# A change to a kernel

A Trainium2 kernel in raw Bass. Each change is traced through the code before it is run; then its result is given, and at the end why.

## The inputs

From the reference program:

~~~python
kernel_name = 'mk_flamingo_gated_d2_seqx_r4_7be636'
~~~

The reference program's inputs, by name, type and shape:

~~~text
x: float32 [16, 112, 256]
ctx_1024: float32 [16, 375, 256]
mask_BxS2_ik0: int32 [16, 375]
g_xattn: float32 [2]
g_ffn: float32 [2]
L0_xattn_ln_t_g: float32 [256]
L0_xattn_ln_t_b: float32 [256]
L0_xattn_ln_a_g: float32 [256]
L0_xattn_ln_a_b: float32 [256]
L0_xattn_Wq: float32 [256, 256]
L0_xattn_bq: float32 [256]
L0_xattn_Wk: float32 [256, 256]
L0_xattn_bk: float32 [256]
L0_xattn_Wv: float32 [256, 256]
L0_xattn_bv: float32 [256]
L0_xattn_ln_p_g: float32 [256]
L0_xattn_ln_p_b: float32 [256]
L0_ffn_router_DE: float32 [256, 8]
L0_ffn_w1_eDF: float32 [8, 256, 704]
L0_ffn_w3_eDF: float32 [8, 256, 704]
L0_ffn_w2_eFD: float32 [8, 704, 256]
L0_ffn_ws1_DF: float32 [256, 704]
L0_ffn_ws3_DF: float32 [256, 704]
L0_ffn_ws2_FD: float32 [704, 256]
L1_xattn_w1_w: float32 [256, 256]
L1_xattn_w1_b: float32 [256]
L1_xattn_w2_w: float32 [256, 512]
L1_xattn_w2_b: float32 [256]
L1_ffn_Wr: float32 [256, 8]
L1_ffn_rb: float32 [8]
L1_ffn_W1: float32 [8, 256, 512]
L1_ffn_W2: float32 [8, 512, 256]
L1_ffn_W3: float32 [8, 256, 512]
L1_ffn_Ws1: float32 [256, 512]
L1_ffn_Ws2: float32 [512, 256]
L1_ffn_Ws3: float32 [256, 512]
~~~

## The kernel

This version passes the check below. Parts that the changes do not touch are left out, as marked.

~~~python
from contextlib import ExitStack
import concourse.bass as bass
from concourse import mybir
F32 = mybir.dt.float32
I32 = mybir.dt.int32
B16 = mybir.dt.bfloat16
ACT = mybir.ActivationFunctionType
ALU = mybir.AluOpType
AX_X = mybir.AxisListType.X
P = 128
NB, T, S, D = 16, 112, 375, 256
KD = D // P
SJ = 3
SR = S // SJ
SPLIT = 112
KV1 = 8
YR = 4
FR = 8
LOADS = ({3: 0, 6: 1, 9: 2, 12: 3}, {0: 0, 2: 1, 5: 2, 7: 3, 9: 4, 11: 5, 13: 6, 15: 7})
DRAIN = NB - 1
ROOT = ((0.703952253, 0.703952253 * 2.38924456), (0.5 * (1.0 + 3.2e-7), 1.5 * (1.0 + 3.2e-7)))
E = 8
SCALE = D ** -0.5
EPS = 1e-5
BIG = 3.0e38
GT = 4
GN = GT * T
FIRST, LAST = -4, NB + 5
VECTORS, SMALL = 6, 11
class Layer:
    def __init__(self, n, F, K, parts, by_dve):
        self.n, self.F, self.K = n, F, K
        self.FC = -(-F // P)
        self.parts, self.width = parts, P // parts
        self.tiles = -(-(NB * T * K // self.width + E - 1) // parts)
        self.steps = NB * T // self.width
        self.by_dve, self.by_act = range(1, by_dve + 1), range(by_dve + 1, parts)
        self.halves = -(-F // 512)
        self.FH = F // self.halves
        self.early = NB // GT - 1
        self.row = D + 1 - n
        self.loop_hi = 4 + (self.tiles - 4) // 4 * 4
    def half(self, c):
        return self.rows(c) <= P // 2
    def rows(self, c):
        return min(P, self.F - c * P)
LAYERS = (Layer(0, 704, 1, 1, 0), Layer(1, 512, 2, 4, 2))
class Arena:
    def __init__(self, *parts):
        self.parts = [[t, a, b] for t, a, b in parts]
    def take(self, *shape):
        n = 1
        for s in shape:
# ... lines 54 to 67 left out
class Count:
    def __init__(self, sem, start=0):
        self.sem, self.start = sem, start
    def at(self, value):
        return value + self.start if self.start else value
class Steps:
    def __init__(self, count):
        self.sem, self.n, self.base = count.sem if count else None, 0, 0
    def one(self):
        self.n += 1
        return 1
    def total(self):
        return self.n if isinstance(self.base, int) else self.base + self.n
def kv_slot(l, b):
    return b % 4 if l.n == 0 else (2, 3, 4, 0, 1, 5, 6, 7)[b % KV1]
def read_order(l):
    return (1, 2, 0, 3) if l.n == 0 else (1, 0, 2, 3)
def ups(l, g, c):
    return g * (l.FC - l.half(l.FC - 1)) + c + 1
def due(value):
    return not isinstance(value, int) or value > 0
def upto(value, most):
    return min(value, most) if isinstance(value, int) else value
def has(b, n=NB):
    return not isinstance(b, int) or 0 <= b < n
def tile_of(t, b):
    return t[0:T, bass.ds(b, 1), :].rearrange("p a d -> p (a d)")
def flamingo(nc, x, ctx, mask, g_xattn, g_ffn, ln_t_g, ln_t_b, ln_a_g, ln_a_b, Wq, bq, Wk, bk, Wv, bv, ln_p_g,
# ... lines 96 to 101 left out
    with stack:
        def sb(name, cols, dt=F32):
            return stack.enter_context(nc.sbuf_tensor(name, [P, cols], dt))
        def sem(name):
            return stack.enter_context(nc.semaphore(name))
        yg = [nc.dram_tensor(f"returned{l.n}", [NB * T * l.K + l.tiles * P, D], F32, kind="Internal").ap()
              for l in LAYERS]
        mask_rows = nc.dram_tensor("mask_rows", [NB, S], F32, kind="Internal").ap()
        xn_rows = [nc.dram_tensor(f"xn_rows{l.n}", [NB, T, l.row], F32, kind="Internal").ap() for l in LAYERS]
        WCOLS = LAYERS[0].F * 4 * E + LAYERS[0].FC * D * E
        W = sb("expert_weights", WCOLS)
        xs_t = sb("x_stream", NB * D)
        xnT_t = sb("xn_turned", KD * NB * T)
        R = sb("work", 7936)
        KT = sb("layer_constants", 1792)
        fixed = sb("fixed", 800)
        ints = sb("ints", 184, I32)
        ps = stack.enter_context(nc.psum_tensor("ps", [P, 8, 512], F32))
        xs = xs_t[:, :].rearrange("p (b d) -> p b d", b=NB)
        xnT = xnT_t[:, :].rearrange("p (k n) -> p k n", k=KD)
        def expert_views(l):
            n13 = E * 4 * l.F
            gu = W[:, 0:n13].rearrange("p (e m k f) -> p e m k f", e=E, m=2, k=KD)
            back = W[:, n13:n13 + E * l.FC * D].rearrange("p (e c d) -> p e c d", e=E, c=l.FC)
            return gu, back
# ... lines 127 to 133 left out
        before = f.take(T // 2).bitcast(B16)
# ... lines 135 to 150 left out
        token_w = f.take(NB, 2)
        tile_expert = ints[:, 0:120]
        slot_token, slot_dest = ints[:, 120:152], ints[:, 152:184]
        kept = {}
        def both_layers(name, l, total):
            if name not in kept:
                kept[name] = sem(name)
            return Count(kept[name], total * l.n)
        def one_layer(kind, name, l):
            return Count(sem(f"{kind}{l.n}_{name}"))
# ... lines 161 to 164 left out
        A, B = [], []
        for l in LAYERS:
# ... lines 167 to 280 left out
            m.ntile, m.cum, m.cum2 = sar.take(E), sar.take(E), sar.take(E)
            m.posf = sar.take(NB * l.K)
            m.tlf, m.pmf = sar.take(NB * l.K), sar.take(NB * l.K)
            m.found, m.parts = sar.take(l.tiles), sar.take(2 * l.tiles)
            m.slotf, m.second = sar.take(l.tiles), sar.take(l.tiles)
            m.tile_no, m.texp = sar.take(l.tiles * l.parts), sar.take(l.tiles * l.parts)
            m.padf, m.padz = sar.take(l.tiles), sar.take(l.tiles)
            m.pad_i = sar.take(l.tiles).bitcast(I32)
            m.colf = sar.take(P // 2).bitcast(B16)
            m.bank_no = sar.take(NB * l.K // 2).bitcast(B16)
            m.token_no = sar.take(1)
            m.tcmp = sar.take(l.tiles * l.parts, E)
            m.rev_i, m.thr_i, m.tile_i, m.bank_i, m.token_i = (sar.take(n).bitcast(I32)
                                                               for n in (E, l.steps, l.tiles * l.parts, NB * l.K, 1))
            m.col_i = m.tcmp.rearrange("p a b -> p (a b)")[:, 0:P].bitcast(I32)
            if l.n == 0:
                m.g = [R[:, 2688:2688 + l.row], *(KT[:, 448 + u * l.row:448 + (u + 1) * l.row] for u in range(3))]
# ... lines 298 to 322 left out
            m.late_done = one_layer("f", "late_done", l)
            m.weights_in = one_layer("f", "weights_in", l)
            m.shared_in = one_layer("f", "shared_in", l)
            m.back_in = one_layer("f", "back_in", l)
# ... lines 327 to 330 left out
            m.disp_pe = both_layers("f_disp_pe", l, 1)
            m.disp_ready = both_layers("f_disp_ready", l, 1)
            m.lk_ready = both_layers("f_lk_ready", l, 1)
            m.gate_ready = both_layers("f_gate_ready", l, 1)
            m.own_dve = one_layer("f", "own_dve", l)
            m.tab_ready = both_layers("f_tab_ready", l, 1)
            m.tab_done = both_layers("f_tab_done", l, 1)
# ... lines 338 to 400 left out
        DMAS = [3 + (l.F % P > 0) for l in LAYERS]
        def attention_left(eng, l):
            a = A[l.n]
            eng.wait_ge(a.final_read.sem, a.final_read.at(NB))
            eng.wait_ge(a.logits_ready.sem, a.logits_ready.at(NB))
            eng.wait_ge(a.xnT_ready.sem, a.xnT_ready.at(NB))
            if l.n == 0:
                eng.wait_ge(a.x_done.sem, a.x_done.at(NB))
            eng.wait_ge(a.xb_ready.sem, a.xb_ready.at(NB))
            for s in (a.rows_out0, a.rows_out1):
                eng.wait_ge(s.sem, s.at(16 * NB // 2))
        def loop(body):
            for i in range(FIRST, LAST):
                body(i, i % 4)
        def run_tiles(eng, l, body, first):
            for i in range(first, l.tiles + 1):
                body(i, i % 4)
# ... lines 418 to 436 left out
        def store(eng, j):
            eng.dma_start(out[j:j + 1].rearrange("a t d -> t (a d)"), tile_of(xs, j)).then_inc(B[1].out_done.sem, 16)
        block = stack.enter_context(nc.Block())
        @block.sync
        def _(sp):
            a = a0 = A[0]
            def x_load(lo, hi):
                sp.dma_start(xs[0:T, lo:hi], x[lo:hi].rearrange("b t d -> t b d")).then_inc(x_in[hi.bit_length() - 2], 16)
            def ctx_load(l, b):
                if not has(b):
# ... lines 447 to 460 left out
            def mask_load(l, b):
                if not has(b):
                    return
                a = A[l.n]
                if due(b - 1):
                    sp.wait_ge(a.max_ready.sem, a.max_ready.at(b - 1))
                row = mask_rows[bass.ds(b, 1), :].rearrange("a s -> (a s)")
                mask_in = (a.mask_in0, a.mask_in1)
                sp.dma_start(a.mask_add[0:T, b % 2], row.partition_broadcast(T)).then_inc(mask_in[b % 2].sem, 16)
            def y_load(b):
                if not has(b):
                    return
                a = A[1]
                if due(b + 1 - YR):
                    sp.wait_ge(a.x2_done.sem, a.x2_done.at(b + 1 - YR))
                sp.dma_start(a.y[0:T, b % YR], yg[0][bass.ds(b * T, T), :]).then_inc(a.y_in[b % YR].sem, 16)
# ... lines 477 to 512 left out
            def experts(l):
                a, m = A[l.n], B[l.n]
                load_shared(sp, l)
                if l.n == 0:
                    for e in range(4, E - 1):
                        load_expert(sp, l, 4 * e, m.weights_in)
                if l.n == 0:
                    sp.wait_ge(m.slots_ready.sem, m.slots_ready.at(1))
# ... lines 521 to 535 left out
            def fin_load(j):
                if j >= NB:
                    return
                if j >= FR:
                    sp.wait_ge(m.fin_ready.sem, m.fin_ready.at(j - FR + 1))
                src = yg[1][0:2 * NB * T, :].rearrange("(k n) d -> n k d", k=2)[j * T:(j + 1) * T]
                sp.dma_start(m.fin[0:T, j % FR], src).then_inc(m.fin_in[j % FR].sem, 16)
# ... lines 543 to 553 left out
        def _(act):
            a0 = A[0]
            for r, v in enumerate((ln_t_b, ln_a_b, bq, bk, ln_t_g, ln_a_g)):
                act.dma_start(a0.vrow[r:r + 1], v.unsqueeze(0)).then_inc(vectors_in, 16)
            def setup(l):
                a = A[l.n]
# ... lines 560 to 587 left out
            def attention(l):
                a = A[l.n]
                def body(i, u):
                    e = LOADS[l.n].get(i, E)
                    if e < E:
                        load_expert(act, l, 4 * e, B[l.n].weights_in)
                    b = i + 2
                    if has(b):
# ... lines 596 to 690 left out
            def gates(l):
                m = B[l.n]
                act.wait_ge(m.lk_ready.sem, m.lk_ready.at(1))
                nc.scalar.activation(token_w[0:T].rearrange("p b k -> p k b")[:, 0:l.K], m.lw[0:T, 0:l.K], ACT.Sigmoid
                                     ).then_inc(m.gate_ready.sem, 1)
                if l.n == 0:
                    act.wait_ge(m.gate_ready.sem, m.gate_ready.at(1))
                    act.dma_start(xn_rows[0][:, :, D:D + 1].rearrange("b t a -> t b a"), token_w[0:T, :, 0:1],
                                  allow_slow_non_contiguous=True).then_inc(m.gates_stored.sem, 16)
            def shared(l, late=False):
                a, m = A[l.n], B[l.n]
                def group(g):
                    for c in range(l.FC):
                        n = g * l.FC + c
                        r = l.rows(c)
                        act.wait_ge(m.gate_done.sem, m.gate_done.at(n + 1))
                        if due(n - 1):
                            act.wait_ge(m.mid_ready.sem, m.mid_ready.at(n - 1))
                        nc.scalar.activation(m.silu_s[c % 2][0:r], ps[0:r, c % 2, 0:GN], ACT.Silu
                                             ).then_inc(m.silu_ready.sem, 1)
                        if g == 1:
                            if l.half(c):
                                up = ps[r:2 * r, c % 2, 0:GN]
                            else:
                                act.wait_ge(m.up_done.sem, m.up_done.at(ups(l, g, c)))
                                up = ps[0:r, 2 + c % 2, 0:GN]
                            nc.scalar.copy(m.midT_s[0:r, c], up).then_inc(m.up_copied.sem, 1)
                        if g == 1 and c == 0:
                            gates(l)
                        if (g, c) == (2, 2) and l.by_act:
                            act.wait_ge(m.slots_ready.sem, m.slots_ready.at(1))
                            copy_half(l, 0, 0)
                            copy_half(l, 0, 1)
                if late:
                    act.wait_ge(m.shared_done.sem, m.shared_done.at(l.early))
                    group(NB // GT - 1)
                    return
                act.wait_ge(a.cross_done.sem, a.cross_done.at(NB))
                act.wait_ge(a.final_done.sem, a.final_done.at(NB))
                for g in range(1, l.early):
                    group(g)
            def copy_half(l, i, half):
                m = B[l.n]
                if not l.by_act or i >= l.tiles:
                    return
                done = (m.rgate_done, m.rup_done)[half]
                copied = (m.gate_copied_a, m.up_copied_a)[half]
                if i:
                    act.wait_ge(done.sem, done.at(i))
                for c in l.by_act:
                    e = act.value_load(tile_expert[0:1, bass.ds(i * l.parts + c, 1)], min_val=0, max_val=E - 1)
                    nc.scalar.copy(m.copy_gu[c - 1][:, half].rearrange("p k f -> p (k f)"),
                                   wgu[l.n][:, bass.ds(e, 1), half].rearrange("p a k f -> p (a k f)")
                                   ).then_inc(copied.sem, 1)
            def copy_back(l, i):
                m = B[l.n]
                if not l.by_act or i >= l.tiles:
                    return
                if i:
                    act.wait_ge(m.rout_done.sem, m.rout_done.at(i))
                for c in l.by_act:
                    e = act.value_load(tile_expert[0:1, bass.ds(i * l.parts + c, 1)], min_val=0, max_val=E - 1)
                    nc.scalar.copy(m.copy_back[c - 1].rearrange("p c d -> p (c d)"),
                                   wback[l.n][:, bass.ds(e, 1)].rearrange("p a c d -> p (a c d)")
                                   ).then_inc(m.back_copied_a.sem, 1)
# ... lines 756 to 761 left out
                def turn(i, u):
                    if has(i, l.tiles):
                        act.wait_ge(m.gturn_done.sem, m.gturn_done.at(i + 1))
                        nc.scalar.copy(m.gT[:, u % 2], ps[:, 2 if i < 2 else 4, 0:KD * P].rearrange("p (k t) -> p k t", k=KD)
                                       ).then_inc(m.gT_ready.sem, 1)
# ... lines 767 to 808 left out
        def _(pe):
# ... lines 810 to 1003 left out
            def both(l, g, c, bank):
                m = B[l.n]
                r = l.rows(c)
                for k in range(KD):
                    ins = mm(ps[0:2 * r, bank, 0:GN], m.ws_mix[:, k], xnT[:, k, g * GN:(g + 1) * GN],
                             start=(k == 0), stop=(k == KD - 1))
                ins.then_inc(m.gate_done.sem, 1)
            def ranks(l):
                m = B[l.n]
                pe.wait_ge(m.disp_sel.sem, m.disp_sel.at(1))
                sel = m.both[0:T].rearrange("p b e -> p (b e)")
                mm(ps[0:T, 1, 0:NB * E], before[0:T], sel, start=True, stop=True)
                mm(ps[0:T, 3, 0:NB * E], ones_b[0:T], sel, start=True, stop=True).then_inc(m.disp_pe.sem, 1)
            def table(l):
                m = B[l.n]
                pe.wait_ge(m.mid_ready.sem, m.mid_ready.at(2 * l.FC + 1))
                pe.wait_ge(m.tab_ready.sem, m.tab_ready.at(1))
                for j in range(NB * l.K):
                    ins = mm(ps[:, 2, 0:2 * l.tiles], m.ohc[0:T, j], m.tab[0:T, j], start=(j == 0),
                             stop=(j == NB * l.K - 1))
                ins.then_inc(m.tab_done.sem, 1)
            def back(l, g, c):
                a, m = A[l.n], B[l.n]
                if c == 0 and g == 0:
                    pe.wait_ge(a.crossT_ready.sem, a.crossT_ready.at(NB))
                    pe.wait_ge(a.final_read.sem, a.final_read.at(NB))
                    pe.wait_ge(m.back_in.sem, m.back_in.at(16 * (DMAS[l.n] - 2)))
                if c == 0 and g:
                    pe.wait_ge(m.shared_read.sem, m.shared_read.at(GT * g))
# ... lines 1033 to 1085 left out
            def routed_read(l):
                m = B[l.n]
                pe.wait_ge(m.rsilu_ready.sem, m.rsilu_ready.at(l.tiles * l.halves))
                pe.wait_ge(m.rmid_ready.sem, m.rmid_ready.at(l.tiles * l.halves))
# ... lines 1090 to 1110 left out
            def routed(l):
# ... lines 1112 to 1115 left out
                def turn(i, u):
                    if has(i, l.tiles):
                        u = u % 4
                        pe.wait_ge(g_in[u].sem, g_in[u].at(16 * (i // 4 + 1)
                                                      if isinstance(i, int) else 4 * (i - u) + 16))
                        if due(i):
                            pe.wait_ge(m.gT_ready.sem, m.gT_ready.at(i))
                        bank = 2 if i < 2 else 4
                        for k in range(KD):
                            ins = nc.tensor.transpose(ps[:, bank, k * P:(k + 1) * P], m.g[u][:, k * P:(k + 1) * P], ident)
                        ins.then_inc(m.gturn_done.sem, 1)
                def half_copied(i, half):
                    nd, na = len(l.by_dve), len(l.by_act)
                    by_d, by_a = ((m.gate_copied_d, m.gate_copied_a), (m.up_copied_d, m.up_copied_a))[half]
                    pe.wait_ge(by_d.sem, by_d.at((i + 1) * nd))
                    if na:
                        pe.wait_ge(by_a.sem, by_a.at((i + 1) * na))
                def body(i, u):
# ... lines 1134 to 1169 left out
                    if has(i - 1, l.tiles):
# ... lines 1171 to 1185 left out
                        for c in range(l.FC):
                            for q in range(l.parts):
# ... lines 1188 to 1190 left out
                                else:
                                    w = wback[l.n][:, bass.ds(e, 1), c, :].rearrange("p a d -> p (a d)")
                                ins = mm(ps[lo:hi, 7, 0:D], m.midT[:, c, lo:hi], w, start=(c == 0), stop=(c == l.FC - 1))
                        ins.then_inc(m.rout_done.sem, 1)
                    if has(i, l.tiles):
# ... lines 1196 to 1213 left out
                back(l, g, l.FC - 2)
                pe.wait_ge(m.weights_in.sem, m.weights_in.at(16 * DMAS[l.n] * (E - 1 + l.n)))
                if l.n == 0:
                    pe.wait_ge(m.late_in.sem, m.late_in.at(16 * DMAS[0]))
                run_tiles(pe, l, body, 0)
            setup(LAYERS[0])
# ... lines 1220 to 1225 left out
        def _(dve):
# ... lines 1227 to 1231 left out
            def masks(a):
                dve.wait_ge(a.mask_all.sem, a.mask_all.at(16))
                v_.tensor_scalar(a.mask_f[0:NB].rearrange("b (j p) -> b j p", j=SJ),
                                 a.mask_i[0:NB].rearrange("b (p j) -> b j p", j=SJ),
                                 0.0, -BIG, ALU.is_equal, ALU.mult).then_inc(a.mask_sum.sem, 1)
            def weights_before(a):
                dve.wait_ge(vectors_ready, 1)
                dve.wait_ge(ident_ready, 5)
                dve.wait_ge(a.setup_pe.sem, a.setup_pe.at(2))
                v_.tensor_tensor(bq_c, bq_c, ps[:, 4, 0:2], ALU.add).then_inc(bias_own, 1)
                v_.tensor_tensor(bk_c, bk_c, ps[:, 4, 2:4], ALU.add).then_inc(bias_own, 1)
                dve.wait_ge(bias_own, 2)
                v_.tensor_tensor(bqbk, bq_c, bk_c, ALU.mult)
                for k in range(KD):
                    ins = v_.tensor_scalar(a.bvec[:, k], ones, ba_c[:, k:k + 1], None, ALU.mult)
                ins.then_inc(a.setup_dve.sem, 1)
            def weights_after(a):
                dve.wait_ge(small_in, 16 * SMALL)
                dve.wait_ge(tanh_ready, 1)
                v_.tensor_scalar(a.gp, a.gp, tanh_g[:, 0:1], None, ALU.mult)
                v_.tensor_scalar(a.bp, a.bp, tanh_g[:, 0:1], None, ALU.mult).then_inc(a.setup_dve.sem, 1)
                dve.wait_ge(wv_in, 16)
                dve.wait_ge(a.setup_pe.sem, a.setup_pe.at(5))
                v_.tensor_tensor(a.vbias[0:T], a.vbias[0:T], ps[0:T, 5, 0:D], ALU.add)
                for k in range(KD):
                    ins = v_.tensor_scalar(a.Wv[:, k], a.Wv[:, k], ga_c[:, k:k + 1], None, ALU.mult)
                ins.then_inc(a.setup_dve.sem, 1)
                dve.wait_ge(a.setup_dve.sem, a.setup_dve.at(3))
            def attention(l):
                a = A[l.n]
                own, chain = Steps(a.dve_own), Steps(a.dve_chain)
                tanh_a = tanh_g[0:T, l.n:l.n + 1]
                lo = 4
                def body(i, u):
# ... lines 1266 to 1274 left out
                    def newton(n):
                        if not roots or l.n == 0:
                            return
                        dve.wait_ge(chain.sem, chain.total())
                        if n % 3 == 0:
                            v_.scalar_tensor_tensor(newt, guess, -ROOT[n // 3][0], guess, ALU.mult, ALU.mult
                                                    ).then_inc(chain.sem, chain.one())
                        elif n % 3 == 1:
                            v_.tensor_tensor(newt, newt, uvar, ALU.mult).then_inc(chain.sem, chain.one())
                        else:
                            v_.scalar_tensor_tensor(rstd[:, w1, :] if n == 5 else guess, newt, ROOT[n // 3][1], guess,
                                                    ALU.add, ALU.mult).then_inc(chain.sem, chain.one())
                    newton(0)
                    b, v = i, u
                    if has(b):
                        dve.wait_ge(a.scores_done.sem, a.scores_done.at(b + 1))
                        if l.n == 1:
                            v_.tensor_reduce(smax[0:T], ps[0:T, 4, 0:S], AX_X, ALU.max).then_inc(own.sem, own.one())
                        else:
                            mask_in = (a.mask_in0, a.mask_in1)[v % 2]
# ... lines 1295 to 1307 left out
                    if has(b):
                        dve.wait_ge(own.sem, own.total())
                        v_.tensor_scalar(nbias[0:T, v:v + 1], smax[0:T], -SCALE, None, ALU.mult
                                         ).then_inc(a.max_ready.sem, 1)
                    b, v = i + 4, u
# ... lines 1313 to 1391 left out
                    if l.n == 0:
                        v_.tensor_scalar(uvar[:, 0:5], mv[:, w, 0:5, 1], EPS, None, ALU.add
                                         ).then_inc(own.sem, own.one())
                        v_.tensor_scalar(uvar[:, 5:6], mv[:, w, 5:6, 1], 1.0 + EPS, EPS * EPS, ALU.mult,
                                         ALU.add).then_inc(own.sem, own.one())
                    else:
                        v_.tensor_scalar(uvar, mv[:, w, :, 1], EPS, None, ALU.add).then_inc(own.sem, own.one())
                    dve.wait_ge(own.sem, own.total())
                    ins = v_.tensor_scalar(guess.bitcast(I32), uvar.bitcast(I32), -0.5, float(0x5f1ffff9), ALU.mult, ALU.add)
                    if l.n == 0:
                        ins.then_inc(a.guess_ready.sem, 1)
                    else:
                        ins.then_inc(chain.sem, chain.one())
                def late_shared(i):
                    for c in ((0, 1), (2,), (3, 4, 5))[i - FIRST] if i - FIRST < 3 else ():
                        middle(LAYERS[0], NB // GT - 1, c)
                    if i == FIRST + 2:
                        results(LAYERS[0], NB // GT - 1)
                def final(b, v):
# ... lines 1411 to 1417 left out
                    else:
                        v_.tensor_scalar(rinv[0:T, v:v + 1], rinv[0:T, v:v + 1], tanh_a, None, ALU.mult
                                         ).then_inc(own.sem, own.one())
                        dve.wait_ge(own.sem, own.total())
# ... lines 1422 to 1424 left out
                def tail(i, u):
                    b = i + 2
                    if l.n == 1 and has(b):
                        dve.wait_ge(a.xpart_done.sem, a.xpart_done.at(b + 1))
                        dve.wait_ge(a.xb_ready.sem, a.xb_ready.at(b + 1))
                        v_.scalar_tensor_tensor(tile_of(xs, b), ps[0:T, 7, D:2 * D], tanh_a, tile_of(xs, b), ALU.mult,
                                                ALU.add).then_inc(a.xpart_read.sem, 1)
                loop(body)
            def results(l, g):
                m = B[l.n]
                tanh_f = tanh_g[0:T, 2 + l.n:3 + l.n]
                if g < l.early:
                    dve.wait_ge(m.shared_done.sem, m.shared_done.at(g + 1))
                for j in (read_order(l) if g == l.early - 1 else range(GT)):
                    xt = tile_of(xs, g * GT + j)
                    if g >= l.early:
                        dve.wait_ge(m.late_done.sem, m.late_done.at(j + 1))
                    v_.scalar_tensor_tensor(xt, ps[0:T, 4 + j, 0:D], tanh_f, xt, ALU.mult, ALU.add
                                            ).then_inc(m.shared_read.sem, 1)
            def middle(l, g, c):
                m = B[l.n]
                n = g * l.FC + c
                r = l.rows(c)
                dve.wait_ge(m.silu_ready.sem, m.silu_ready.at(n + 1))
                if (g, c) == (2, 0):
                    dve.wait_ge(m.shared_done.sem, m.shared_done.at(2))
                if not l.half(c):
                    dve.wait_ge(m.up_done.sem, m.up_done.at(ups(l, g, c)))
                up = ps[r:2 * r, c % 2, 0:GN] if l.half(c) else ps[0:r, 2 + c % 2, 0:GN]
                v_.tensor_tensor(m.midT_s[0:r, c], m.silu_s[c % 2][0:r], up, ALU.mult
                                 ).then_inc(m.mid_ready.sem, 1)
            def dispatch(l):
                a, m = A[l.n], B[l.n]
                own = Steps(m.own_dve)
                attention_left(dve, l)
                def be(v):
                    return v[0:T].rearrange("p b e -> p (b e)")
                def over_e(v):
                    return v.unsqueeze(2).to_broadcast([T, NB, E])
                def over_b(v):
                    return v.unsqueeze(1).to_broadcast([T, NB, E])
                (v_.tensor_tensor(m.sel[0:T], logits[0:T], over_b(rb_bc[0:T]), ALU.add) if l.n else
                v_.tensor_copy(m.sel[0:T], logits[0:T])).then_inc(own.sem, own.one())
                dve.wait_ge(own.sem, own.total())
                for k in range(l.K):
                    oh = (m.oh0, m.oh1)[k]
                    v_.tensor_reduce(m.mx[0:T], m.sel[0:T], AX_X, ALU.max).then_inc(own.sem, own.one())
                    dve.wait_ge(own.sem, own.total())
                    v_.tensor_tensor(m.eq[0:T], m.sel[0:T], over_e(m.mx[0:T]), ALU.is_equal
# ... lines 1474 to 1479 left out
                    dve.wait_ge(own.sem, own.total())
                    v_.tensor_reduce(m.mx[0:T], m.eq[0:T], AX_X, ALU.max).then_inc(own.sem, own.one())
                    dve.wait_ge(own.sem, own.total())
                    v_.tensor_tensor(oh[0:T], m.eq[0:T], over_e(m.mx[0:T]), ALU.is_equal).then_inc(own.sem, own.one())
# ... lines 1484 to 1488 left out
                    dve.wait_ge(own.sem, own.total())
                    v_.tensor_reduce(m.lk[0:T, k], m.acc[0:T], AX_X, ALU.add).then_inc(own.sem, own.one())
                    dve.wait_ge(own.sem, own.total())
                if l.K == 1:
# ... lines 1493 to 1498 left out
                v_.tensor_copy(m.thr[0:T], m.thr_i[0:T]).then_inc(own.sem, own.one())
                v_.tensor_copy(m.tile_no[0:T], m.tile_i[0:T]).then_inc(own.sem, own.one())
                v_.tensor_copy(m.bank_no[0:T], m.bank_i[0:T]).then_inc(own.sem, own.one())
                v_.tensor_copy(m.token_no[0:T], m.token_i[0:T]).then_inc(own.sem, own.one())
# ... lines 1503 to 1522 left out
                results(l, 0)
                count = src[0:T, NB - 1].unsqueeze(2).to_broadcast([T, E, l.steps])
                v_.tensor_tensor(m.cmp[0:T], count, m.thr[0:T].unsqueeze(1).to_broadcast([T, E, l.steps]),
                                 ALU.is_gt).then_inc(own.sem, own.one())
                dve.wait_ge(own.sem, own.total())
                v_.tensor_reduce(m.ntile[0:T], m.cmp[0:T], AX_X, ALU.add).then_inc(own.sem, own.one())
                dve.wait_ge(own.sem, own.total())
                v_.tensor_copy(m.cum[0:T], m.ntile[0:T]).then_inc(own.sem, own.one())
                dve.wait_ge(own.sem, own.total())
                c1, c2 = m.cum, m.cum2
                d = 1
                while d < E:
                    v_.tensor_copy(c2[0:T, 0:d], c1[0:T, 0:d]).then_inc(own.sem, own.one())
                    v_.tensor_tensor(c2[0:T, d:E], c1[0:T, d:E], c1[0:T, 0:E - d], ALU.add).then_inc(own.sem, own.one())
                    dve.wait_ge(own.sem, own.total())
                    c1, c2 = c2, c1
                    d *= 2
                v_.tensor_tensor(c2[0:T], c1[0:T], m.ntile[0:T], ALU.subtract).then_inc(own.sem, own.one())
                dve.wait_ge(own.sem, own.total())
                v_.tensor_scalar(c2[0:T], c2[0:T], float(l.width), None, ALU.mult).then_inc(own.sem, own.one())
                dve.wait_ge(own.sem, own.total())
                v_.tensor_tensor(dst[0:T], src[0:T], tot, ALU.subtract).then_inc(own.sem, own.one())
                dve.wait_ge(own.sem, own.total())
                v_.tensor_tensor(src[0:T], dst[0:T], m.rank[0:T], ALU.add).then_inc(own.sem, own.one())
                dve.wait_ge(own.sem, own.total())
                v_.tensor_tensor(dst[0:T], src[0:T], over_b(c2[0:T]), ALU.add).then_inc(own.sem, own.one())
                dve.wait_ge(own.sem, own.total())
                for k in range(l.K):
                    oh = (m.oh0, m.oh1)[k]
                    v_.tensor_tensor(m.eq[0:T], oh[0:T], dst[0:T], ALU.mult).then_inc(own.sem, own.one())
                    dve.wait_ge(own.sem, own.total())
                    v_.tensor_reduce(m.posf[0:T].rearrange("p (b k) -> p b k", k=l.K)[:, :, k], m.eq[0:T], AX_X, ALU.add
                                     ).then_inc(own.sem, own.one())
                    dve.wait_ge(own.sem, own.total())
                nt = l.tiles * l.parts
                v_.tensor_tensor(m.tcmp[0:T], m.tile_no[0:T].unsqueeze(2).to_broadcast([T, nt, E]),
                                 c1[0:T].unsqueeze(1).to_broadcast([T, nt, E]), ALU.is_ge).then_inc(own.sem, own.one())
                dve.wait_ge(own.sem, own.total())
                v_.tensor_reduce(m.texp[0:T], m.tcmp[0:T], AX_X, ALU.add).then_inc(own.sem, own.one())
                dve.wait_ge(own.sem, own.total())
                v_.tensor_scalar(tile_expert[0:T, 0:nt], m.texp[0:T], float(E - 1), None, ALU.min
                                 ).then_inc(m.disp_ready.sem, 1)
                n = NB * l.K
                def per_slot(v, w):
                    return v.unsqueeze(2).to_broadcast([T, n, w])
                def per_row(v, w):
                    return v.unsqueeze(1).to_broadcast([T, n, w])
                v_.tensor_scalar(m.padz[0:T], m.tile_no[0:T, 0:l.tiles], 1.0, float(P), ALU.add, ALU.mult).then_inc(own.sem, own.one())
                dve.wait_ge(own.sem, own.total())
                hi, lo = m.tab[0:T, :, 0:l.tiles], m.tab[0:T, :, l.tiles:2 * l.tiles]
                v_.tensor_tensor(hi, per_slot(m.posf[0:T], l.tiles), per_row(m.padz[0:T], l.tiles), ALU.is_ge
                                 ).then_inc(own.sem, own.one())
                dve.wait_ge(own.sem, own.total())
                v_.tensor_reduce(m.tlf[0:T], hi, AX_X, ALU.add).then_inc(own.sem, own.one())
                dve.wait_ge(own.sem, own.total())
                v_.scalar_tensor_tensor(m.pmf[0:T], m.tlf[0:T], -float(P), m.posf[0:T], ALU.mult, ALU.add
                                        ).then_inc(own.sem, own.one())
                v_.tensor_tensor(lo, per_slot(m.tlf[0:T], l.tiles), per_row(m.tile_no[0:T, 0:l.tiles], l.tiles), ALU.is_equal
                                 ).then_inc(own.sem, own.one())
                dve.wait_ge(own.sem, own.total())
                v_.tensor_tensor(hi, lo, per_slot(m.bank_no[0:T], l.tiles), ALU.mult).then_inc(own.sem, own.one())
                dve.wait_ge(own.sem, own.total())
                v_.tensor_scalar(lo, lo, m.token_no[0:T], None, ALU.mult).then_inc(own.sem, own.one())
                for j in range(n):
                    v_.tensor_scalar(m.ohc[0:T, j], m.colf[0:T], m.pmf[0:T, j:j + 1], None, ALU.is_equal
                                     ).then_inc(own.sem, own.one())
                dve.wait_ge(own.sem, own.total())
                dve.nop(nofuse=True).then_inc(m.tab_ready.sem, 1)
                m.dve_steps = own.n
            def found(l):
                m = B[l.n]
                dve.wait_ge(m.tab_done.sem, m.tab_done.at(1))
                v_.tensor_copy(m.parts, ps[:, 2, 0:2 * l.tiles]).then_inc(m.tab_read.sem, 1)
                dve.wait_ge(m.tab_read.sem, m.tab_read.at(1))
                dve.nop(nofuse=True)
                v_.scalar_tensor_tensor(m.found, m.parts[:, 0:l.tiles], float(T), m.parts[:, l.tiles:2 * l.tiles], ALU.mult,
                                        ALU.add).then_inc(m.tab_read.sem, 1)
            def slots(l):
                m = B[l.n]
                own = Steps(m.own_dve)
                own.n = m.dve_steps
                dve.wait_ge(m.tab_read.sem, m.tab_read.at(2))
                dve.nop(nofuse=True)
                found = m.found
                v_.scalar_tensor_tensor(m.padz, found, 0.0, m.padf, ALU.is_equal, ALU.mult).then_inc(own.sem, own.one())
                if l.n == 0:
                    v_.tensor_scalar(slot_token[:, 0:l.tiles], found, -1.0, 0.0, ALU.add, ALU.max
                                     ).then_inc(own.sem, own.one())
                else:
                    v_.tensor_scalar(m.slotf, found, -1.0, 0.0, ALU.add, ALU.max).then_inc(own.sem, own.one())
                dve.wait_ge(own.sem, own.total())
                if l.n == 1:
                    v_.tensor_scalar(m.second, m.slotf, float(NB * T), -float(NB * T), ALU.is_ge, ALU.mult
                                     ).then_inc(own.sem, own.one())
                    dve.wait_ge(own.sem, own.total())
                    v_.tensor_tensor(slot_token[:, 0:l.tiles], m.slotf, m.second, ALU.add).then_inc(own.sem, own.one())
                v_.scalar_tensor_tensor(slot_dest[:, 0:l.tiles], found, -1.0, m.padz, ALU.add, ALU.add
                                        ).then_inc(m.dest_done.sem, 1)
                dve.wait_ge(own.sem, own.total())
                dve.wait_ge(m.dest_done.sem, m.dest_done.at(1))
                dve.nop(nofuse=True).then_inc(m.slots_ready.sem, 1)
            def shared(l):
                for g in range(2, l.early):
                    for c in range(l.FC):
                        middle(l, g, c)
                        if c == 0:
                            results(l, g - 1)
                        if (g, c) == (2, 1):
                            found(l)
                            slots(l)
                            copy_half(l, 0, 0)
                            copy_half(l, 0, 1)
            def copy_half(l, i, half):
                m = B[l.n]
                if not l.by_dve or i >= l.tiles:
                    return
                done = (m.rgate_done, m.rup_done)[half]
                copied = (m.gate_copied_d, m.up_copied_d)[half]
                if i:
                    dve.wait_ge(done.sem, done.at(i))
                for c in l.by_dve:
                    e = dve.value_load(tile_expert[0:1, bass.ds(i * l.parts + c, 1)], min_val=0, max_val=E - 1)
                    v_.tensor_copy(m.copy_gu[c - 1][:, half].rearrange("p k f -> p (k f)"),
                                   wgu[l.n][:, bass.ds(e, 1), half].rearrange("p a k f -> p (a k f)")
                                   ).then_inc(copied.sem, 1)
            def copy_back(l, i):
                m = B[l.n]
                if not l.by_dve or i >= l.tiles:
                    return
                if i:
                    dve.wait_ge(m.rout_done.sem, m.rout_done.at(i))
                for c in l.by_dve:
                    e = dve.value_load(tile_expert[0:1, bass.ds(i * l.parts + c, 1)], min_val=0, max_val=E - 1)
                    v_.tensor_copy(m.copy_back[c - 1].rearrange("p c d -> p (c d)"),
                                   wback[l.n][:, bass.ds(e, 1)].rearrange("p a c d -> p (a c d)")
                                   ).then_inc(m.back_copied_d.sem, 1)
            def routed(l):
                m = B[l.n]
                copy_back(l, 0)
                def out(i, u):
                    if has(i, l.tiles):
                        u = u % 4
                        dve.wait_ge(m.rout_done.sem, m.rout_done.at(i + 1))
                        if not isinstance(i, int) or i >= 2:
                            yscat = (m.yscat0, m.yscat1, m.yscat2, m.yscat3)[(u - 2) % 4]
                            j = i - 2
                            dve.wait_ge(yscat.sem, yscat.at(16 * (j // 4 + 1)
                                                          if isinstance(j, int) else 4 * (j - (u - 2) % 4) + 16))
                        v_.tensor_copy(m.yo[:, u % 2], ps[:, 7, 0:D]).then_inc(m.y_ready.sem, 1)
# ... lines 1672 to 1709 left out
            l, m = LAYERS[1], B[1]
            own = Steps(Count(dve_last))
            dve.wait_ge(m.gate_ready.sem, m.gate_ready.at(1))
            v_.tensor_scalar(token_w[0:T], token_w[0:T], tanh_g[0:T, 3:4], None, ALU.mult).then_inc(own.sem, own.one())
            dve.wait_ge(own.sem, own.total())
            for j in range(0, NB, 2):
# ... lines 1716 to 1730 left out
        def _(pool):
# ... lines 1732 to 1754 left out
            def attention(l):
                a = A[l.n]
                def roots(i):
                    own = Steps(a.root_own)
                    own.n = 7 * (i - FIRST - 1)
                    pool.wait_ge(a.guess_ready.sem, a.guess_ready.at(i - FIRST))
# ... lines 1761 to 1790 left out
            def middle(l, g, c, copied):
                m = B[l.n]
                r = l.rows(c)
                pool.wait_ge(m.silu_ready.sem, m.silu_ready.at(g * l.FC + c + 1))
                pool.wait_ge(m.up_copied.sem, m.up_copied.at(copied + c + 1))
                g_.tensor_tensor(m.midT_s[0:r, c], m.silu_s[c % 2][0:r], m.midT_s[0:r, c], ALU.mult
                                 ).then_inc(m.mid_ready.sem, 1)
# ... lines 1798 to 1816 left out
            def routed(l):
# ... lines 1818 to 1821 left out
                def gather(i):
# ... lines 1823 to 1826 left out
                    if i >= 4:
# ... lines 1828 to 1830 left out
                        pool.nop(nofuse=True)
                    g_.indirect_dma_start(out=m.g[i % 4], out_offset=None, in_=rows,
                                          in_offset=bass.IndirectOffsetOnAxis(ap=slot_token[:, i:i + 1], axis=0)
                                          ).then_inc(g_in[i % 4].sem, 16)
                for i in range(4):
                    gather(i)
                for i in range(l.tiles):
# ... lines 1838 to 1840 left out
                    g_.indirect_dma_start(out=yg[l.n][:, :],
                                          out_offset=bass.IndirectOffsetOnAxis(ap=slot_dest[:, i:i + 1], axis=0),
                                          in_=m.yo[:, i % 2], in_offset=None).then_inc(yscat[i % 4].sem, 16)
            for l in LAYERS:
                if l.n == 1:
                    a = A[1]
                    pool.dma_start(a.b2, w2_b.partition_broadcast(P)).then_inc(a.b2_in.sem, 16)
                    pool.wait_ge(a.b2_in.sem, a.b2_in.at(16))
                    g_.tensor_scalar(a.b2, a.b2, tanh_g[:, 1:2], None, ALU.mult).then_inc(a.setup_dve.sem, 1)
                    pool.wait_ge(a.setup_dve.sem, a.setup_dve.at(1))
                attention(l)
                dispatch(l)
                routed(l)
_INS = ['x', 'ctx_1024', 'mask_BxS2_ik0', 'g_xattn', 'g_ffn', 'L0_xattn_ln_t_g', 'L0_xattn_ln_t_b',
# ... lines 1855 to 1859 left out
_OUTS = [((NB, T, D), 'float32')]
def kernel(**inputs):
# ... lines 1862 to 1867 left out
    for name in _INS:
        a = _np.ascontiguousarray(inputs[name])
        arrays[f"in_{name}_dram"] = a
        args.append(nc.dram_tensor(f"in_{name}_dram", a.shape, _mybir.dt.from_np(a.dtype), kind="ExternalInput").ap())
    for i, (shape, dtype) in enumerate(_OUTS):
        dt = _mybir.dt.from_np(_np.dtype(dtype))
        args.append(nc.dram_tensor(f"out_{i}_dram", shape, dt, kind="ExternalOutput").ap())
# ... lines 1875 to 1879 left out
~~~

## The check

Each version is built for the chip and then run in the instruction-level simulator with its race detector on. The run must end, and the outputs must be finite and agree with the reference within bounds. A version can fail by a data race, a semaphore race, a deadlock, NaN or inf, wrong values, a read of memory that it has not written, or a refusal by the build. The simulator fills memory that was never written with NaN and refuses most reads of bytes that still belong to an earlier tile. The race detector takes semaphore waits and drains, with what follows from them, as order. Queue order serves between TensorE's matmuls and transposes, except in the row-tile case below; on another engine it does not order a compute instruction's write after an earlier compute instruction's read, whatever the distance. It also counts as data races, when nothing orders them, two engines on one PSUM bank and 32-partition quadrant, reads included; two matmuls from different row tiles of one tiling mode into one bank and quadrant; and two Pool instructions in which different Q7 cores both read or both write the same 16 partitions, the cores being counted from each operand's start partition. A wait on an engine's compute instruction covers its earlier compute instructions. Most reads of SBUF or PSUM bytes last written under another tensor's name are refused, padding included.

## Change 1, to the kernel above

~~~diff
--- before.py
+++ after.py
@@ -23,6 +23,7 @@
 SCALE = D ** -0.5
 EPS = 1e-5
 BIG = 3.0e38
+WHOLE = 1.5 * 2.0 ** 23
 GT = 4
 GN = GT * T
 FIRST, LAST = -4, NB + 5
@@ -719,6 +720,7 @@
                             gates(l)
                         if (g, c) == (2, 2) and l.by_act:
                             act.wait_ge(m.slots_ready.sem, m.slots_ready.at(1))
+                            act.wait_ge(m.weights_in.sem, m.weights_in.at(16 * DMAS[l.n] * E))
                             copy_half(l, 0, 0)
                             copy_half(l, 0, 1)
                 if late:
@@ -1554,27 +1556,18 @@
                     v_.tensor_reduce(m.posf[0:T].rearrange("p (b k) -> p b k", k=l.K)[:, :, k], m.eq[0:T], AX_X, ALU.add
                                      ).then_inc(own.sem, own.one())
                     dve.wait_ge(own.sem, own.total())
-                nt = l.tiles * l.parts
-                v_.tensor_tensor(m.tcmp[0:T], m.tile_no[0:T].unsqueeze(2).to_broadcast([T, nt, E]),
-                                 c1[0:T].unsqueeze(1).to_broadcast([T, nt, E]), ALU.is_ge).then_inc(own.sem, own.one())
-                dve.wait_ge(own.sem, own.total())
-                v_.tensor_reduce(m.texp[0:T], m.tcmp[0:T], AX_X, ALU.add).then_inc(own.sem, own.one())
-                dve.wait_ge(own.sem, own.total())
-                v_.tensor_scalar(tile_expert[0:T, 0:nt], m.texp[0:T], float(E - 1), None, ALU.min
-                                 ).then_inc(m.disp_ready.sem, 1)
                 n = NB * l.K
                 def per_slot(v, w):
                     return v.unsqueeze(2).to_broadcast([T, n, w])
                 def per_row(v, w):
                     return v.unsqueeze(1).to_broadcast([T, n, w])
-                v_.tensor_scalar(m.padz[0:T], m.tile_no[0:T, 0:l.tiles], 1.0, float(P), ALU.add, ALU.mult).then_inc(own.sem, own.one())
+                v_.tensor_scalar(m.tlf[0:T], m.posf[0:T], 1.0 / P, 0.5 / P - 0.5, ALU.mult, ALU.add).then_inc(own.sem, own.one())
+                dve.wait_ge(own.sem, own.total())
+                v_.tensor_scalar(m.tlf[0:T], m.tlf[0:T], WHOLE, None, ALU.add).then_inc(own.sem, own.one())
+                dve.wait_ge(own.sem, own.total())
+                v_.tensor_scalar(m.tlf[0:T], m.tlf[0:T], -WHOLE, None, ALU.add).then_inc(own.sem, own.one())
                 dve.wait_ge(own.sem, own.total())
                 hi, lo = m.tab[0:T, :, 0:l.tiles], m.tab[0:T, :, l.tiles:2 * l.tiles]
-                v_.tensor_tensor(hi, per_slot(m.posf[0:T], l.tiles), per_row(m.padz[0:T], l.tiles), ALU.is_ge
-                                 ).then_inc(own.sem, own.one())
-                dve.wait_ge(own.sem, own.total())
-                v_.tensor_reduce(m.tlf[0:T], hi, AX_X, ALU.add).then_inc(own.sem, own.one())
-                dve.wait_ge(own.sem, own.total())
                 v_.scalar_tensor_tensor(m.pmf[0:T], m.tlf[0:T], -float(P), m.posf[0:T], ALU.mult, ALU.add
                                         ).then_inc(own.sem, own.one())
                 v_.tensor_tensor(lo, per_slot(m.tlf[0:T], l.tiles), per_row(m.tile_no[0:T, 0:l.tiles], l.tiles), ALU.is_equal
@@ -1588,6 +1581,19 @@
                                      ).then_inc(own.sem, own.one())
                 dve.wait_ge(own.sem, own.total())
                 dve.nop(nofuse=True).then_inc(m.tab_ready.sem, 1)
+                m.dve_steps, m.last_tile = own.n, c1
+            def tile_experts(l):
+                m = B[l.n]
+                own = Steps(m.own_dve)
+                own.n = m.dve_steps
+                nt = l.tiles * l.parts
+                v_.tensor_tensor(m.tcmp[0:T], m.tile_no[0:T].unsqueeze(2).to_broadcast([T, nt, E]),
+                                 m.last_tile[0:T].unsqueeze(1).to_broadcast([T, nt, E]), ALU.is_ge).then_inc(own.sem, own.one())
+                dve.wait_ge(own.sem, own.total())
+                v_.tensor_reduce(m.texp[0:T], m.tcmp[0:T], AX_X, ALU.add).then_inc(own.sem, own.one())
+                dve.wait_ge(own.sem, own.total())
+                v_.tensor_scalar(tile_expert[0:T, 0:nt], m.texp[0:T], float(E - 1), None, ALU.min
+                                 ).then_inc(m.disp_ready.sem, 1)
                 m.dve_steps = own.n
             def found(l):
                 m = B[l.n]
@@ -1628,8 +1634,11 @@
                         if c == 0:
                             results(l, g - 1)
                         if (g, c) == (2, 1):
+                            tile_experts(l)
                             found(l)
                             slots(l)
+                            if l.n == 1:
+                                dve.wait_ge(B[1].weights_in.sem, B[1].weights_in.at(16 * DMAS[l.n] * E))
                             copy_half(l, 0, 0)
                             copy_half(l, 0, 1)
             def copy_half(l, i, half):
~~~

### Trace

1. The diff, hunk by hunk.
- A constant `WHOLE = 1.5 * 2.0 ** 23` is added.
- ACT `shared`, at `(2, 2)` when `l.by_act`: an added wait on `weights_in` for `16 * DMAS[l.n] * E`.
- DVE `dispatch`: the `tcmp`/`texp`/`tile_expert` block leaves. The `padz`/`hi`/reduce path to `m.tlf` becomes three `tensor_scalar` ops. `m.last_tile = c1` is kept.
- DVE `tile_experts(l)` is new: it writes `m.tcmp`, `m.texp` and `tile_expert`, and increments `own_dve` twice and `disp_ready` once.
- DVE `shared`, at `(2, 1)`: `tile_experts(l)` goes before `found(l)`, and for layer 1 a `weights_in` wait goes before `copy_half`.

2. Is the rounding trick equal to the old count? The old value counts the t with `posf >= 128(t+1)`, which is floor(posf/128) up to `l.tiles`. Layer 0 has 14 + 7 = 21 tiles. Layer 1 has 112 + 7 = 119 quarter tiles, so 30 tiles. Positions therefore stay below 3840.
With posf = 128k + r, the first op gives k + r/128 + 1/256 - 1/2. Every term is a multiple of 1/256 and small, so it is exact in fp32, which is the Vector engine's compute type in the Trainium skill's VectorE page. The fraction around k runs from -0.49609 (r = 0) to +0.49609 (r = 127).
Adding 12582912 lands between 2^23 and 2^24, where the fp32 spacing is 1.
- k = 0, r = 0: 12582911.504 is nearer 12582912, giving 0.
- k = 5, r = 64: 5.00391 gives 5.
- k = 29, r = 127: 29.496 gives 29.

No tie arises. The sum is stored in `m.tlf`, an fp32 `sar.take` without bitcast, before the subtraction, so the rounding does happen. Negative positions would differ, but `posf` sums a 0/1 one-hot times a slot position, which is not negative. The values agree.

3. Are the three in-place ops ordered? Before the first stands the loop's `dve.wait_ge(own.sem, own.total())` after the `posf` reduce. After each op the same wait follows, the third included, ahead of the `pmf` and `lo` readers. Each op reads and writes identical addresses, so no partial overlap arises in a two-port mode. Operands are SBUF fp32 with immediates, which is legal on the Vector engine.

4. Does anything still need what the removed lines wrote?
`padz` was scratch there. `slots` writes all of it (`v_.scalar_tensor_tensor(m.padz, found, 0.0, m.padf, ...)`) and waits `own.total()` before `slot_dest` reads it.
`hi` was scratch, then rewritten by `v_.tensor_tensor(hi, lo, per_slot(m.bank_no...))`. That line stays, covers the whole `hi` slice, and comes after a wait on the `lo` write. The following `lo` update writes bytes that this instruction reads, with no wait between. Could that be a write after a read in queue order? The printed pair has no wait between `dve.wait_ge(own...)` after `hi` and `lo`, so it must be checked against the text: `hi` increments own, then `dve.wait_ge(own.sem, own.total())`, then `v_.tensor_scalar(lo, lo, ...)`. The wait is there, so the suspicion was a misreading.

5. Is `c1` still the inclusive sum when read late? The doubling runs d = 1, 2, 4: `c1` becomes `cum2`, `cum`, `cum2`. The offsets then go into `c2`, which is `cum`. Nothing printed later writes `cum2`, so `m.last_tile` is `cum2` and holds inclusive tile counts. `m.tile_no` is only read after its copy. Both were covered by waits before the `tab_ready` nop.

6. Is `m.tcmp` free later? `m.col_i` is a view of its first 128 columns, and feeds `m.colf`, which `ohc` reads in `dispatch`. Writing `tcmp` later only helps that. `m.parts`, `m.found`, `m.padf` from the same arena are in use at `(2, 1)` as well, so the arena is meant to live until then. The arena bounds and left-out views are not printed, so an overlap with a shared-expert buffer cannot be ruled out or shown.

7. The own counts. `dispatch` leaves `m.dve_steps = own.n = N`, with every increment waited for. `tile_experts` starts at N, increments to N+1, waits, reaches N+2, waits, and sets `m.dve_steps = N+2`. `slots` continues at N+3. `found` uses `tab_read` only. No increment is in flight at either handover, and no wait can be met by a different one.

8. Is `tile_expert` visible to its readers? On DVE, `slots` comes after its write and waits `dest_done.at(1)` on a later DVE instruction. The check counts a wait on a compute instruction as covering the engine's earlier compute instructions. The `value_load` in `copy_half` follows that wait. ACT waits `slots_ready`, incremented by the nop after the same wait. No printed line has a PE wait on `disp_ready`. The increment remains one per layer, so `at(1)` means 1 and then 2 as before.

9. Can the later `disp_ready` form a cycle? DVE reaches `tile_experts` at `(2, 1)` after `silu_ready` for n = 2·FC+1 and after the gate matmuls of chunks 0 and 1 of group 2. PE `table` waits `mid_ready` at 2·FC+1 and `tab_ready`, both delivered before `tile_experts`. Nothing printed waits on `disp_ready` before the routed part. A PE wait on it ahead of group 2 would deadlock, but no printed line has one, and PE first needs expert numbers in the tile loop, behind `back(l, g, l.FC - 2)`.

10. Can the new `weights_in` waits be met? `DMAS[1]` is 3, as 512 % 128 = 0, so the value is 16·3·8 = 384. PE waits for `16 * DMAS[l.n] * (E - 1 + l.n)` = 384 on the same semaphore in layer 1. `LOADS[1]` issues experts 0 to 7 at i = 0, 2, 5, 7, 9, 11, 13, 15, all within ACT's attention loop and before ACT's `shared`. The loads cannot depend on layer 1's shared group 2. The semaphore is `one_layer`, so its start is 0. The wait asks for the full total, which the Trainium skill's DMA page says is the only value that shows all data landed. ACT's wait runs only for layer 1, as `by_act` of layer 0 is `range(1, 1)`, empty. DVE's is guarded by `l.n == 1`.

11. Weighing. Arithmetic, ordering, counts and totals all close. The riskiest new access is the late write of `tile_expert` read by the copies; it closes by `dve.wait_ge(m.dest_done.sem, m.dest_done.at(1))` ahead of `slots_ready`. What remains is the unseen arena overlap and the place of any PE wait on `disp_ready` in left-out lines. The forecast is a pass.

Verdict before the run: it passes the check (chance of passing: 86 in 100).

### Result

The version passed the check. It also gave the right result on a Trainium2 chip.

## Why change 1 passed

A near version produced NaN or inf:

~~~text
NonfiniteError: returned0 has 6656 nan elements, 23.214285714285715%
~~~

From that version to this one:

~~~diff
--- before.py
+++ after.py
@@ -24,5 +24,5 @@
 EPS = 1e-5
 BIG = 3.0e38
-WHOLE = 2.0 ** 23
+WHOLE = 1.5 * 2.0 ** 23
 GT = 4
 GN = GT * T
~~~

The new `m.tlf` must be a whole tile number, because `ALU.is_equal` compares it with `m.tile_no`. The code computes posf/128 + 1/256 - 1/2, adds `WHOLE`, then subtracts it. In tile 0 the argument starts at -0.49609. With `WHOLE = 1.5 * 2.0 ** 23` the sum stays between 2^23 and 2^24, where the fp32 spacing is 1, so it rounds to 0.

With `2.0 ** 23` a negative argument drops the sum below 2^23, where the spacing is 0.5. Positions 0 to 31 give arguments from -0.49609 to -0.25391 and round to -0.5. Position 32 gives -0.24609 and rounds to 0. Up to 32 assignments then match no tile. Their `lo` and `hi` entries are zero, `found` misses them, and their rows of `yg[0]` are never scattered.

The message names `returned0`, the DRAM tensor behind `yg[0]`. 6656 is 26 rows of 256. The stated 23.214285714285715% is 6656 of 28672, or 26 of 112 rows, the shape that `y_load` reads for one bank. Likely 26 of the lost positions belong to tokens of that bank. The rule is fp32 spacing applied to the code's constant. The VectorE page supports it with its FP32 compute. The message confirms the missing rows.

The trace in hindsight. The forecast was right. Step 2 decided it: it worked position 0 of tile 0 (12582911.504 to 12582912), the very case where the near version fails, and rested on the spacing of 1. Step 4 says "with no wait between"; in fact `dve.wait_ge(own.sem, own.total())` stands between the `hi` multiply and the `lo` update, as the same step then corrects. The other recounted figures hold: 21 and 30 tiles, `cum2` as the last sum, N+2, 384.

Step 6 left the arena overlap open and step 9 the place of any PE wait on `disp_ready`. Both rested on left-out lines, as did step 10's claim that the loads cannot depend on group 2. The pass settles these doubts for the check, and the chip gave the right result.

To carry over. When a count by comparison is replaced by adding and subtracting a large fp32 constant, check the most negative argument: the sum must stay where the spacing is 1, which 2^23 itself does not ensure.
